# A change to a kernel

A Trainium2 kernel in raw Bass. Each change is traced through the code before it is run; then its result is given, and at the end why.

## The inputs

From the reference program:

~~~python
kernel_name = 'mk_audio_tower_d1_tok_audfeat256_r4_3b5fea'
~~~

The reference program's inputs, by name, type and shape:

~~~text
x: float32 [4, 750, 128]
L0_tok_kernel: float32 [3, 128, 64]
L0_tok_bias: float32 [64]
L0_tok_beta: float32 [64]
L0_tok_moving_mean: float32 [64]
L0_tok_moving_var: float32 [64]
L0_attn_Wqkv: float32 [64, 1536]
L0_attn_bqkv: float32 [1536]
L0_attn_W0: float32 [512, 64]
L0_attn_b0: float32 [64]
L0_ffn_w1s: float32 [255, 64]
L0_ffn_b1s: float32 [255]
L0_ffn_w2s: float32 [255, 64, 64]
L0_ffn_b2s: float32 [255, 64]
~~~

## The kernel

This version passes the check below. Parts that the changes do not touch are left out, as marked.

~~~python
from contextlib import ExitStack
import numpy as np
import concourse.bass as bass
from concourse import mybir
B, NIN, CIN = 4, 750, 128
TAPS, D = 3, 64
N = NIN - TAPS + 1
H = 8
NPAIR = H // 2
DEPTH = 8
NODES = 2 ** DEPTH - 1
LEAVES = 2 ** (DEPTH - 1)
P = 128
NT = -(-N // P)
# ... lines 15 to 24 left out
TT = B * NT
XP = 125
XB = NIN // XP
# ... lines 28 to 37 left out
G = 32
OVG = 96
STAT = LEAVES * G
SLOTS = STAT + OVG * G
ST_TILES, OV_TILES = STAT // P, OVG * G // P
F_TILES = ST_TILES + OV_TILES
C_ONE, C_H, C_ID = D, D + 1, 2 * D + 1
RW = C_ID + 1
# ... lines 46 to 51 stand in the diff
LOWN = T6 + 2 ** 6 + 2
LOWZ = 2
LOW = ((T03, (0, 1, 2, 3)), (T45, (4, 5)), (T6, (6,)))
def tower(nc, x, k_tok, bias, beta, mean, var, Wqkv, bqkv, W0, b0, w1s, b1s, w2s, b2s, rows, hbuf, out):
    f32, f16, bf16, i32, u32 = (mybir.dt.float32, mybir.dt.float16, mybir.dt.bfloat16,
                                mybir.dt.int32, mybir.dt.uint32)
    ALU = mybir.AluOpType
    ACT = mybir.ActivationFunctionType
    X = mybir.AxisListType.X
    ctx = ExitStack()
    with ctx:
        def sb(name, shape, dt=f32):
            return ctx.enter_context(nc.sbuf_tensor(name, shape, dt))
        def sem(name):
            return ctx.enter_context(nc.semaphore(name))
# ... lines 67 to 84 left out
        xT = pre[:, 3072:3072 + B * NIN // 2].bitcast(bf16).rearrange("p (r n) -> p r n", r=B)
        hn = pre[:, 4608:6144].rearrange("p (b t d) -> p b t d", b=B, t=NT)
        gT = pre[:, 3072:3072 + TH].bitcast(bf16)
        mT, Ct, Xt = [pre[:, 3072 + TH * n:3072 + TH * (n + 1)].bitcast(f16) for n in (1, 2, 3)]
# ... lines 89 to 102 left out
        zrow = sb("zrow", [P, RW])
# ... lines 104 to 122 left out
        ones = sb("ones", [P, P], bf16)
        sel = sb("sel", [P, 2])
        valid = sb("valid", [P, NT])
        nm = sb("nm", [P, 4, 2 * NT])
        sm = sb("sm", [P, 4, 2 * NT])
        at = sb("at", [P, 8, 2 * NT])
        ln1 = sb("ln1", [P, 2, 4, NT])
# ... lines 130 to 135 stand in the diff
        one16 = sb("one16", [P, 2], f16)
        ogi = sb("ogi", [P, 2], i32)
        (c_thr, c_jm, c_j32, c_last, c_new, c_cap, c_d0, c_d1, c_cnt, c_grp, c_on, c_dn, c_up, c_end, c_w, c_n1, c_a,
         c_mid, c_new0) = [slice(n, n + 1) for n in range(19)]
        col = sb("col", [P, 19])
        db = sb("db", [P, 2], bf16)
        pathb = sb("pathb", [P, LEAVES], bf16)
        pathr = sb("pathr", [P, LEAVES], bf16)
        pth = sb("pth", [P, 3, LEAVES])
        giota = sb("giota", [P, LEAVES])
        ind = sb("ind", [P, OVG], bf16)
        gw = sb("gw", [P, 4, DEPTH])
        warm = sb("warm", [1, 1])
        lamf = sb("lamf", [1, OVG])
        lami = sb("lami", [1, OVG // 2], i32)
        lam4 = sb("lam4", [1, OVG // 4], i32)
        lamq = sb("lamq", [1, OVG], i32)
# ... lines 153 to 174 left out
        (s_par, s_w, s_bq, s_w0, s_w1, s_b1, s_tab, s_low, s_fill, s_id, s_segs) = [
            sem(n) for n in ("params_in", "wqkv_in", "bq_in", "w0_in", "w1_in",
                             "b1_in", "table_in", "low_table_in", "rows_filled", "consts_ready", "rows_written")]
        (s_sgn, s_xtp, s_xtc, s_cv, s_h, s_hn, s_sum, s_rs, s_xn, s_hi, s_xhl, s_xhp, s_xhT, s_wh, s_wq, s_bnb, s_kq,
         s_hb) = [sem(n) for n in (
            "signs", "x_blocks_T", "x_blocks_copied", "conv_done", "bn_scaled", "h_ready", "ln_sums", "ln_rstd", "ln_x",
            "x_hi", "x_lo", "xhat_T", "xhat_copied", "wq_hi", "wq_split", "bn_rows", "kq_ready", "h_plus_b0")]
        (s_full, s_fa, s_fd, s_score, s_exp, s_first, s_pf, s_max, s_qc, s_kc, s_lo, s_prod, s_mhi, s_ch, s_cl, s_cb) = [sem(n) for n in (
            "bank_filled", "bank_freed_by_act", "bank_freed_by_dve", "scores", "exps", "first_qk_out", "first_qk", "maxima", "qk_hi_q", "qk_hi_k", "qk_lo", "qk_prod",
            "vw0_hi", "bias_row_hi", "bias_row_lo", "bias_rows")]
        s_hw = [sem(f"h_rows_written{g}") for g in range(B)]
        s_hr = [sem(f"h_rows_in{b}") for b in range(B)]
        s_xin = [sem(f"x_in{b}") for b in range(B)]
# ... lines 188 to 198 stand in the diff
        vs, ps_, as_ = sem("vector_step"), sem("pool_step"), sem("scalar_step")
        def chain(engine, s):
            n = [0]
            def link(ins):
                n[0] += 1
                ins.then_inc(s, 1)
                engine.wait_ge(s, n[0])
            return link
        NU = B * NPAIR
        AHEAD = 2
        LASTB = NU - NPAIR
        FIRST = [("xb", 2), ("xb", 3), ("cv", 1)]
        def fills(u, i):
            b, ph = u // NPAIR - 1, u % NPAIR
# ... lines 213 to 217 left out
            f += {(0, 2): [("wt", 0)], (0, 8): [("wm", 0)], (0, 10): [("wt", 1)], (1, 1): [("xh", 1)],
                  (1, 8): [("wm", 1)], (1, 10): [("wt", 2)], (1, 11): [("cv", 2)], (2, 8): [("wm", 2)], (2, 9): [("cb", 0)],
                  (2, 11): [("cv", 3)], (3, 8): [("xh", 2)], (3, 10): [("w1", 0)], (4, 6): [("xh", 3)]}.get((u, i), [])
            if 0 <= b < B - 1 and ph < 2 and i in (7, 9, 11):
                f.append(("yt", b, 3 * ph + (i - 7) // 2))
            if u == NU - 2:
                f += {7: [("yq", 0)], 9: [("yq", 1)], 11: [("yq", 2)]}.get(i, [])
            if u == NU - 1:
                f += {5: [("t", b, 0)], 6: [("t", b, 1)], 7: [("L", b, 0)], 8: [("L", b, 1)], 9: [("yp", u - 1, 0)],
                      10: [("A", b, 0)], 11: [("yp", u - 1, 1)]}.get(i, [])
            if (u, i) == (7, 11):
                f.append(("pc", 0))
# ... lines 230 to 237 stand in the diff
                      (1, 3): [("L", b, 1)], (1, 4): [("sl", b - 1)], (1, 5): [("A", b, 0)], (1, 6): [("A", b, 1)],
                      (2, 0): [("pf", b)], (2, 2): [("sl", b)]}.get((ph, i), [])
            return f
        ZERO_AT, ZPARTS = 5, 5
        assert LEAVES * E1 % ZPARTS == 0
        CENTERED = {0: 1, 2: 2, 3: 3}
        NORMED = {(0, 8): 1, (3, 1): 2, (4, 1): 3}
# ... lines 245 to 255 left out
        STEPS = [(u, i) for u in range(NU + NPAIR) for i in range(2 * NT)]
        order, freed = list(FIRST), {}
# ... lines 258 to 266 left out
        freed.update({f: (s_fd, n + 1) for n, f in enumerate(by_dve)})
        def full(f):
            return s_full, number[f] + 1
        def zone(f):
            return E[number[f] % 2]
# ... lines 272 to 279 left out
        def _(sp):
# ... lines 281 to 317 left out
            for w in range(NU):
# ... lines 319 to 322 left out
                for half_ in range(2):
                    if half_:
                        sp.wait_ge(s_lo, 2 * w + 1)
                    dst = slice(half_ * D, (half_ + 1) * D)
                    for a in range(2):
                        src = slice(a * D, (a + 1) * D)
                        sp.dma_start(qst[dst, r, a, 0:N], hl[src, c, 0, half_, 0:N]).then_inc(s_st[r], 16)
                sp.wait_ge(s_lo, 2 * w + 2)
                for half_ in range(2):
                    dst = slice(half_ * D, (half_ + 1) * D)
# ... lines 333 to 347 left out
                if w == 5:
                    sp.dma_start(rows.rearrange("(t p) c -> p t c", p=P),
                                 zrow[:].unsqueeze(1).to_broadcast([P, F_TILES, RW])).then_inc(s_fill, 16)
# ... lines 351 to 379 left out
            sp.wait_ge(s_goff, 1)
# ... lines 381 to 391 left out
        def _(pool):
# ... lines 393 to 400 left out
            pool.sem_inc(s_id, 1)
# ... lines 402 to 408 left out
            pool.sem_inc(s_bnp, 1)
# ... lines 410 to 439 left out
            pool.sem_inc(s_id, 1)
            def x_lo(b):
                pool.wait_ge(s_hi, b + 1)
                gp.tensor_tensor(xhl[:, b % 2, :, 1, :], xn[:, b % 2], xhl[:, b % 2, :, 0, :],
                                 ALU.subtract).then_inc(s_xhl, 1)
# ... lines 445 to 449 left out
            def h_bias(b):
# ... lines 451 to 454 left out
                gp.tensor_tensor(hv, hv, b0r[0:XP].unsqueeze(1).to_broadcast([XP, NT, D]), ALU.add).then_inc(s_hb, 1)
# ... lines 456 to 465 left out
            def path_matrix():
# ... lines 467 to 472 left out
                for lv in range(1, DEPTH):
                    link(gp.affine_select(out=col[:, c_w], in_=col[:, c_w], compare_op=ALU.is_ge,
                                          fill=float(LEAVES // 2 ** lv), base=2 ** lv - 2, pattern=[[0, 1]],
                                          channel_multiplier=-1))
                link(gp.tensor_tensor(col[:, c_a], col[:, c_n1], col[:, c_w], ALU.mult))
                link(gp.tensor_scalar(col[:, c_a], col[:, c_a], -float(LEAVES), 1.0, ALU.add, ALU.mult))
                link(gp.tensor_scalar(col[:, c_mid], col[:, c_w], 0.5, 0.0, ALU.mult, ALU.add))
                link(gp.tensor_tensor(col[:, c_mid], col[:, c_mid], col[:, c_a], ALU.add))
                link(gp.tensor_tensor(col[:, c_end], col[:, c_w], col[:, c_a], ALU.add))
                for n, (c, f) in enumerate(((c_a, -1.0), (c_mid, 2.0), (c_end, -1.0))):
                    link(gp.tensor_scalar(pth[:, n, :], giota[:], col[:, c], f, ALU.is_ge, ALU.mult))
                link(gp.tensor_tensor(pth[:, 0, :], pth[:, 0, :], pth[:, 1, :], ALU.add))
                link(gp.tensor_tensor(pth[:, 0, :], pth[:, 0, :], pth[:, 2, :], ALU.add))
                link(gp.affine_select(out=pathb[:], in_=pth[:, 0, :], compare_op=ALU.is_ge, fill=0.0, base=LEAVES - 2,
                                      pattern=[[0, LEAVES]], channel_multiplier=-1))
                link(gp.tensor_scalar(pathr[:], pathb[:], 0.5, 1.0, ALU.is_ge, ALU.mult))
                pool.sem_inc(s_path, 1)
            def w1_columns(t, n):
                return t[0:E1].rearrange("p (e o) -> p e o", o=E1)[:, n, D]
            def leaf_columns():
# ... lines 493 to 495 left out
                link(gp.tensor_copy(w1_columns(w7, slice(0, LEAVES)), w1T[:, LEAVES - 1:NODES]))
                pool.sem_inc(s_wc, 1)
            def low_columns():
                for e0, lvs in LOW:
                    m, k = 2 ** lvs[-1], len(lvs)
                    for i, lv in enumerate(lvs):
                        n = 2 ** lv
                        last = gp.tensor_copy(
                            w1_columns(wlow, slice(e0 + i, e0 + m * k, k)).rearrange("p (n r) -> p n r", n=n),
                            w1T[:, n - 1:2 * n - 1].unsqueeze(2).to_broadcast([E1, n, m // n]))
                link(last)
                pool.sem_inc(s_wc, 1)
            def part_lo(kind, w):
# ... lines 509 to 515 left out
                gp.tensor_tensor(hl[:, c, n, 1, 0:N], (q32, k32)[n][:, c, 0:N], hl[:, c, n, 0, 0:N],
                                 ALU.subtract).then_inc(s_lo, 1)
            def qk_prod(w):
                if w == 0:
                    pool.wait_ge(*full(("xb", B - 1)))
                if w >= 3:
                    pool.wait_ge(*full(("d", w - 3)))
                gp.tensor_tensor(qk[:, w % 3, 0:N], q32[:, w % 2, 0:N], k32[:, w % 2, 0:N],
                                 ALU.mult).then_inc(s_prod, 1)
# ... lines 525 to 528 left out
            def add_heads(b, t):
                k = NT * b + t
                pool.wait_ge(s_wyv, k + 1)
# ... lines 532 to 537 left out
                gp.tensor_tensor(hv, hv, pw[:, 0:D], ALU.add).then_inc(s_hy, 1)
            def add_two():
                pool.wait_ge(s_wyv, NT * (B - 1) + 3)
# ... lines 541 to 545 left out
                gp.tensor_tensor(hv, hv, pw[:, :, D:P], ALU.add).then_inc(s_hy, 1)
                pool.wait_ge(s_hy, NT * (B - 1) + 1)
            def add_pair(w):
                pool.wait_ge(s_wyv, NT * (B - 1) + 5)
# ... lines 550 to 552 left out
                gp.tensor_tensor(hv, hv, pw[:, :, 1, :], ALU.add).then_inc(s_hy, 1)
                pool.wait_ge(s_hy, NT * (B - 1) + 2)
            def ln2_squares(b):
                pool.wait_ge(s_h2, b + 1)
                bt = slice(b * NT, (b + 1) * NT)
                link(gp.tensor_scalar(ln2[:, 2, :], ln2[:, 0, :], -1.0 / D, 0.0, ALU.mult, ALU.add))
                link(gp.tensor_tensor(cent[:, 0], xrow[:, bt, C_H:C_ID],
                                      ln2[:, 2, :].unsqueeze(2).to_broadcast([P, NT, D]), ALU.add))
                gp.tensor_tensor(sq[:], cent[:, 0], cent[:, 0], ALU.mult).then_inc(s_c2, 1)
            def ln2_rstd(b):
                pool.wait_ge(s_ss2, b + 1)
                link(gp.tensor_scalar(ln2[:, 2, :], ln2[:, 1, :], 1.0 / D, LN_EPS, ALU.mult, ALU.add))
                link(gp.tensor_tensor(ln2[:, 3, :], ln2[:, 2, :], half[:, 0:NT], ALU.pow))
            def ln2_x(b):
                bt = slice(b * NT, (b + 1) * NT)
                gp.tensor_tensor(xrow[:, bt, 0:D], cent[:, 0],
                                 ln2[:, 3, :].unsqueeze(2).to_broadcast([P, NT, D]), ALU.mult).then_inc(s_xh2, 1)
            def scatter(t, slots, done):
# ... lines 571 to 576 stand in the diff
                pool.wait_ge(s_slot, b + 1)
                for t in range(b * NT, (b + 1) * NT):
                    scatter(t, slot, s_segs)
            part_lo("q", 1)
            part_lo("k", 1)
            qk_prod(0)
            qk_prod(1)
            link(gp.memset(xrow[:, :, C_H:C_ID], 0.0))
            pool.sem_inc(s_id, 1)
            rstd1(1)
            for u in range(NU + NPAIR):
                b, ph = u // NPAIR - 1, u % NPAIR
                if u in (3, 4):
                    x_lo(u - 1)
                if 0 <= b < B - 1 and ph == 3:
# ... lines 592 to 599 left out
                if u == 2:
                    rstd1(2)
                    path_matrix()
                if u == 3:
                    rstd1(3)
                    h_bias(0)
                    h_bias(1)
                if ZERO_AT <= u < ZERO_AT + ZPARTS:
                    pool.wait_ge(s_prod, u + AHEAD + 1)
                    leaf_zeros(u - ZERO_AT)
                if u == ZERO_AT + ZPARTS:
                    leaf_columns()
# ... lines 612 to 623 stand in the diff
                if u == NU - 1:
                    add_pair(u - 1)
                if u == NU:
                    ln2_rstd(B - 1)
                    pool.sem_inc(s_rs2, 1)
            own_slots(B - 2)
            own_slots(B - 1)
# ... lines 631 to 633 left out
            pool.wait_ge(s_goff, 1)
            groups = pool.value_load(nact[0:1, 0:1], min_val=0, max_val=OVG)
# ... lines 636 to 657 left out
        def _(pe):
            mm = nc.tensor.matmul
            pe.wait_ge(s_id, 1)
            def take(f):
                if number[f] >= 2:
                    pe.wait_ge(*freed[order[number[f] - 2]])
                return zone(f)
# ... lines 665 to 687 left out
            for n in range(2):
                last = mm(Z[3][:, 512 + n * D:512 + (n + 1) * D], bnp[:, n:n + 1].to_broadcast([D, P]), idf[0:D, 0:D],
# ... lines 690 to 695 left out
            def project(kind, w, part, z):
                b, j = divmod(w, NPAIR)
# ... lines 698 to 706 left out
            def diagonal(w, n):
# ... lines 708 to 713 left out
                z = zone(("d", w)) if w < NU - 1 else Z[0]
# ... lines 715 to 717 left out
                if n == 2:
                    last.then_inc(s_full if w < NU - 1 else s_dl, 1)
# ... lines 720 to 777 left out
            def x2_T(b, n):
                z = take(("t", b, n))
                pe.wait_ge(s_xh2, b + 1)
# ... lines 781 to 784 left out
            def path_counts():
                z = take(("pc", 0))
                pe.wait_ge(s_path, 1)
                mm(z[:, 0:1], pathr[:], ones[:, 0:1], start=True, stop=True).then_inc(s_full, 1)
# ... lines 789 to 798 left out
            def group_prefix(b):
                z = take(("pf", b))
                pe.wait_ge(s_dg, b + 1)
# ... lines 802 to 805 left out
            def slots(b):
                z = take(("sl", b))
                pe.wait_ge(s_xt, b + 1)
                pe.wait_ge(s_vn, b + 1)
# ... lines 810 to 892 left out
            pe.wait_ge(*freed["sl", B - 1])
            mm(Z[3][0:32, 512:512 + OVG], ones[:, 0:32], ind[:], start=True, stop=True).then_inc(s_lam, 1)
# ... lines 895 to 928 left out
            def overflow_products(k, leaves):
# ... lines 930 to 932 left out
                for g in range(4):
# ... lines 934 to 940 left out
                    leaf = nc.tensor.snap(own & LEAVES - 1 if g < 3 else own)
# ... lines 942 to 954 left out
            pe.wait_ge(s_goff, 1)
# ... lines 956 to 958 left out
            pe.wait_ge(s_wc, 2)
# ... lines 960 to 965 left out
            groups = pe.value_load(nact[0:1, 0:1], min_val=0, max_val=OVG)
# ... lines 967 to 974 left out
        def _(act):
# ... lines 976 to 983 left out
            def w_hi(g):
                if g == 0:
                    act.wait_ge(s_w, 32)
                gs = slice(g * H * D, (g + 1) * H * D)
                sc_.copy(wq[:, 0, gs].rearrange("p (h d) -> p h d", h=H),
                         wst[:, gs].rearrange("p (d h) -> p h d", h=H)).then_inc(s_wh, 1)
            def x_hi(b):
                act.wait_ge(s_xn, b + 1)
                if b >= 2:
                    act.wait_ge(*(full(("xh", b - 2)) if b > 2 else (s_xhp, 1)))
# ... lines 994 to 1007 left out
            def qk_out(kind, w, part, z):
                b, j = divmod(w, NPAIR)
# ... lines 1010 to 1013 left out
                for c in PARTS[part]:
                    g = (base + c) % 3
                    bv = (bq8 if kind == "q" else bq)[:, g * NPAIR + j:g * NPAIR + j + 1]
# ... lines 1017 to 1024 left out
            def v_bias_rows():
                act.wait_ge(*full(("cb", 0)))
                sc_.copy(c32[:, 0, :], zone(("cb", 0))[0:3, 0:H * D]).then_inc(s_fa, 1)
# ... lines 1028 to 1033 left out
            def take(f):
# ... lines 1035 to 1038 left out
                act.wait_ge(*full(f))
                z = zone(f)
                if kind in "qk":
                    qk_out(*f, z).then_inc(s_fa, 1)
                elif kind == "xb":
                    x_copy(f[1], z).then_inc(s_fa, 1)
                elif kind == "xh":
                    xhat_copy(f[1], z).then_inc(s_fa, 1)
                elif kind == "wt":
                    if f[1]:
                        act.wait_ge(*full(("wm", f[1] - 1)))
                    sc_.copy(wvT, z[0:D, 0:H * D].rearrange("p (h c) -> p h c", h=H).unsqueeze(2).to_broadcast(
                        [D, H, 2, D])).then_inc(s_fa, 1)
                elif kind == "w1":
                    act.wait_ge(s_id, 2)
                    sc_.mul(w1T[0:D, NODES:256], idf[0:D, 0:1], 0.0)
                    sc_.copy(w1T[0:D, 0:NODES], z[0:D, 0:NODES]).then_inc(s_fa, 1)
                else:
                    _, b, n = f
                    if b:
                        act.wait_ge(*full(("L", b - 1, n)))
                    sc_.copy(xT2[:, TH * n:TH * n + TH], z[0:E1, 0:TH]).then_inc(s_fa, 1)
            def exps(u, i):
# ... lines 1062 to 1068 stand in the diff
            def diag_exp(w):
                act.wait_ge(s_dd, w + 1)
                av = at[0:XP, w % 8]
                sc_.activation(av, av, ACT.Exp).then_inc(s_ex, 1)
            def table_zeros():
                act.wait_ge(s_score, 2 * NT * NU)
                m = LOWN * E1 // LOWZ
                for n in range(LOWZ):
                    sc_.copy(wlow[D:P, n * m:(n + 1) * m], zrow[D:P, 0:1].to_broadcast([D, m])).then_inc(s_zl, 1)
                sc_.copy(xsT[D:P].rearrange("p r c -> p (r c)"), zrow[D:P, 0:1].to_broadcast([D, 1536])).then_inc(s_zl, 1)
            def vw0_hi(g):
                act.wait_ge(*full(("wm", g)))
                sc_.copy(mw[:, 0, g * H * D:(g + 1) * H * D], zone(("wm", g))[:, 0:H * D]).then_inc(s_mhi, 1)
# ... lines 1082 to 1101 left out
            for u in range(NU + NPAIR):
                for i in range(2 * NT):
# ... lines 1104 to 1113 left out
                    if 1 <= u <= NU and i == (4 if u < NU else 0):
                        diag_exp(u - 1)
# ... lines 1116 to 1124 left out
            def gates(k, y):
# ... lines 1126 to 1130 left out
                sc_.activation(w, w, ACT.Gelu).then_inc(s_gelu, 1)
            def weigh_first(k):
                act.wait_ge(s_gelu, k + 1)
# ... lines 1134 to 1147 left out
            act.wait_ge(s_goff, 1)
            groups = act.value_load(nact[0:1, 0:1], min_val=0, max_val=OVG)
            for m in range(ST_TILES // 4, F_TILES // 4):
                with act.If(groups > 4 * (4 * m - ST_TILES)):
                    for k in range(4 * m, 4 * m + 4):
                        if k >= ST_TILES + 2:
                            act.wait_ge(s_wy, k - 1)
                        for g in range(4):
                            act.wait_ge(s_y, banks(k) + g + 1)
                            yw = yv[g * G:(g + 1) * G, k % 2].rearrange("p h l o -> p (h l o)")
                            sc_.copy(yw[:, E1:DEPTH * E1], OWN[g][0:G, 0:7 * E1]).then_inc(s_yv, 1)
# ... lines 1159 to 1166 left out
        def _(dve):
            v = nc.vector
            link = chain(dve, vs)
            def signs(b):
                dve.wait_ge(s_xin[b], 16)
                v.tensor_scalar(sgn[:, b * XB:(b + 1) * XB, :], xin[:, b * XB:(b + 1) * XB, :], 0.0, 0.5,
                                ALU.is_ge, ALU.subtract).then_inc(s_sgn, 1)
            signs(0)
            dve.wait_ge(s_par, 16 * 5)
            v.tensor_scalar(kq[:], kk[:], 0.0, 0.5, ALU.is_ge, ALU.subtract).then_inc(s_kq, 1)
            signs(1)
            def center(b, n, z):
                hv = hn[:, b]
                c, l = cent[:, b % 2], ln1[:, b % 2]
                if n == 0:
                    dve.wait_ge(*(full(("cv", b)) if b else (s_cv, 1)))
# ... lines 1183 to 1186 left out
                    v.tensor_tensor(hv, cv, bn[:, 0:1, :].to_broadcast([P, NT, D]), ALU.mult).then_inc(done[0], 1)
                    dve.wait_ge(*done)
                elif n == 1:
                    v.tensor_tensor(hv, hv, bn[:, 1:2, :].to_broadcast([P, NT, D]), ALU.add).then_inc(s_hn, 1)
                    dve.wait_ge(s_hn, b + 1)
                elif n == 2:
                    link(v.tensor_reduce(l[:, 0, :], hv, X, ALU.add))
                    link(v.tensor_scalar(l[:, 0, :], l[:, 0, :], -1.0 / D, None, ALU.mult))
                elif n == 3:
                    link(v.tensor_tensor(c, hv, l[:, 0, :].unsqueeze(2).to_broadcast([P, NT, D]), ALU.add))
                elif n == 4:
                    link(v.tensor_tensor(sq[:], c, c, ALU.mult))
                else:
                    link(v.tensor_reduce(l[:, 1, :], sq[:], X, ALU.add))
                    v.tensor_scalar(l[:, 2, :], l[:, 1, :], 1.0 / D, LN_EPS, ALU.mult, ALU.add).then_inc(s_sum, 1)
# ... lines 1202 to 1205 left out
            def first_lo(kind):
                n = "qk".index(kind)
                dve.wait_ge((s_qc, s_kc)[n], 1)
                v.tensor_tensor(hl[:, 0, n, 1, 0:N], (q32, k32)[n][:, 0, 0:N], hl[:, 0, n, 0, 0:N],
                                ALU.subtract).then_inc(s_lo, 1)
            def normalise(b):
# ... lines 1212 to 1215 left out
                v.tensor_tensor(xn[:, b % 2], cent[:, b % 2], l[:, 3, :].unsqueeze(2).to_broadcast([P, NT, D]),
                                ALU.mult).then_inc(s_xn, 1)
# ... lines 1218 to 1220 left out
            for g in range(3):
                dve.wait_ge(s_wh, g + 1)
                gs = slice(g * H * D, (g + 1) * H * D)
                v.tensor_tensor(wq[:, 1, gs].rearrange("p (h d) -> p h d", h=H),
                                wst[:, gs].rearrange("p (d h) -> p h d", h=H),
                                wq[:, 0, gs].rearrange("p (h d) -> p h d", h=H), ALU.subtract).then_inc(s_wq, 1)
            dve.wait_ge(s_bq, 32)
            for a in range(2):
                hs = slice(a * D, (a + 1) * D)
                ins = v.tensor_copy(bq[hs, :].rearrange("p (g j) -> p g j", g=3), bqn[hs, :, a::2])
            link(ins)
            v.tensor_scalar(bq8[:], bq[:], D ** -0.5, None, ALU.mult).then_inc(s_bq8, 1)
# ... lines 1233 to 1245 left out
            def diag_shift(w):
                dve.wait_ge(s_max, 2 * NT * (w + 1))
                dve.wait_ge(*(full(("d", w)) if w < NU - 1 else (s_dl, 1)))
                z = zone(("d", w)) if w < NU - 1 else Z[0]
                v.tensor_tensor(at[0:XP, w % 8], z[0:XP, 0:2 * NT], nm[0:XP, w % 4], ALU.add).then_inc(s_dd, 1)
                dve.wait_ge(s_dd, w + 1)
                if w < NU - 1:
# ... lines 1253 to 1264 stand in the diff
                w0 = NPAIR * b % 8
                av = at[0:XP, w0:w0 + NPAIR, :].rearrange("p j (a t) -> p t j a", a=2)[:, t].unsqueeze(3).to_broadcast(
                    [XP, NPAIR, 2, D])
                v.tensor_tensor(prod[0:XP, k % 4].rearrange("p (j a o) -> p j a o", j=NPAIR, a=2),
                                zone(("yt", b, t))[0:XP].rearrange("p (j a o) -> p j a o", j=NPAIR, a=2),
                                av, ALU.mult).then_inc(s_wyv, 1)
                dve.wait_ge(s_wyv, k + 1)
# ... lines 1272 to 1278 stand in the diff
                ts = slice(2 * n, 2 * n + 2)
                w0 = LASTB % 8
                av = at[0:XP, w0:w0 + 2, :].rearrange("p j (a t) -> p t (j a)", a=2)[:, ts].unsqueeze(3).to_broadcast(
                    [XP, 2, 4, D])
                v.tensor_tensor(two_prod[0:XP, ts].rearrange("p t (h o) -> p t h o", o=D),
                                zone(("yq", n))[0:XP].rearrange("p (t h o) -> p t h o", t=2, o=D),
                                av, ALU.mult).then_inc(s_wyv, 1)
                dve.wait_ge(s_wyv, k + 1)
# ... lines 1287 to 1293 stand in the diff
                ts = slice(4 * n, min(4 * n + 4, NT))
                m = ts.stop - ts.start
                av = at[0:XP, w % 8].rearrange("p (a t) -> p t a", a=2)[:, ts].unsqueeze(3).to_broadcast([XP, m, 2, D])
                v.tensor_tensor(pair_prod[0:XP, w % 2, ts],
                                zone(("yp", w, n))[0:XP, 0:m * P].rearrange("p (t a o) -> p t a o", t=m, a=2),
                                av, ALU.mult).then_inc(s_wyv, 1)
                dve.wait_ge(s_wyv, k + 1)
                dve.sem_inc(s_fd, 1)
            def last_heads(w):
                hv = xrow[0:XP, TT - NT:TT, C_H:C_ID]
                pw = pair_prod[0:XP, w % 2]
                dve.wait_ge(s_hy, NT * (B - 1) + 2)
                link(v.tensor_tensor(hv, hv, pw[:, :, 0, :], ALU.add))
                v.tensor_tensor(hv, hv, pw[:, :, 1, :], ALU.add).then_inc(s_hy, 1)
            def vw0_lo(g):
                dve.wait_ge(s_mhi, g + 1)
                gs = slice(g * H * D, (g + 1) * H * D)
                v.tensor_tensor(mw[:, 1, gs], zone(("wm", g))[:, 0:H * D], mw[:, 0, gs],
                                ALU.subtract).then_inc(s_fd, 1)
            def path_threshold():
                dve.wait_ge(*full(("pc", 0)))
                v.tensor_scalar(col[:, c_thr], zone(("pc", 0))[:, 0:1], -0.5, None, ALU.add).then_inc(s_fd, 1)
            def right_turns(b, n):
                dve.wait_ge(*full(("L", b, n)))
                if b:
                    dve.wait_ge(*full(("A", b - 1, n)))
                v.tensor_scalar(gT[:, n * TH:(n + 1) * TH], zone(("L", b, n))[:, 0:TH], 0.0, None,
                                ALU.is_gt).then_inc(s_fd, 1)
            def leaf_of_token(b, n):
                dve.wait_ge(*full(("A", b, n)))
                if n == 0:
                    dve.wait_ge(*freed["pc", 0])
                    if b:
                        dve.wait_ge(*full(("sl", b - 1)))
                v.tensor_scalar(mT[:, n * TH:(n + 1) * TH], zone(("A", b, n))[:, 0:TH], col[:, c_thr], None,
                                ALU.is_ge).then_inc(s_fd, 1)
            def leaf_ranks(b):
                dve.wait_ge(*freed["A", b, 1])
                v.memset(mT[:, 2 * HALF - 1:4 * HALF:2 * HALF], 0.0).then_inc(s_mt, 1)
# ... lines 1333 to 1339 stand in the diff
                link(v.tensor_scalar(ogi[:, 1:2], ogi[:, 0:1], 5, None, ALU.arith_shift_right))
                link(v.tensor_copy(col[:, c_on], ogi[:, 1:2]))
                link(v.tensor_tensor(col[:, c_dn], col[:, c_on], col[:, c_grp], ALU.subtract))
                v.tensor_copy(db[:, 0:1], col[:, c_dn])
                link(v.tensor_copy(db[:, 1:2], col[:, c_grp]))
                dve.sem_inc(s_dg, 1)
            def rank_of_token(b):
                v.tensor_tensor(Xt, Ct, mT, ALU.mult).then_inc(s_xt, 1)
            def old_terms():
                v.tensor_scalar(col[:, c_cap], col[:, c_grp], float(G), float(G + 1), ALU.mult, ALU.add)
                v.tensor_tensor(leaf[:, 1:2], col[:, c_jm], col[:, c_cnt], ALU.add)
                link(v.tensor_scalar(leaf[:, 2:3], col[:, c_cnt], -1.0, float(G + 1), ALU.mult, ALU.add))
                link(v.tensor_tensor(leaf[:, 3:4], col[:, c_cap], col[:, c_cnt], ALU.subtract))
                v.tensor_copy(col[:, c_cnt], col[:, c_new0])
                link(v.tensor_copy(col[:, c_grp], col[:, c_on]))
            def group_slots(b):
                dve.wait_ge(*full(("pf", b)))
                z = zone(("pf", b))
                link(v.tensor_scalar(col[:, c_new], z[:, 0:1], float(G), float(STAT + 1), ALU.mult, ALU.add))
                link(v.tensor_copy(col[:, c_end], z[:, 1:2]))
                if b == B - 1:
                    link(v.tensor_copy(nact[:], z[0:1, 2:3]))
                dve.sem_inc(s_fd, 1)
                v.scalar_tensor_tensor(ind[:], giota[:, 0:OVG], col[:, c_end], ind[:], ALU.is_ge, ALU.add)
                link(v.tensor_tensor(col[:, c_new], col[:, c_new], col[:, c_cap], ALU.subtract))
                v.tensor_tensor(leaf[:, 4:5], col[:, c_last], col[:, c_j32], ALU.subtract)
                link(v.tensor_tensor(leaf[:, 5:6], col[:, c_new], col[:, c_last], ALU.subtract))
                if b:
                    dve.wait_ge(*full(("sl", b - 1)))
                link(v.tensor_copy(leaf16[:, 0, :], leaf[:]))
                v.tensor_tensor(leaf16[:, 1, :], leaf[:], leaf16[:, 0, :], ALU.subtract).then_inc(s_vn, 1)
# ... lines 1371 to 1376 stand in the diff
                z = zone(("sl", b))[0:XP, 0:6 * NT].rearrange("p (t c) -> p t c", c=6)
                e = beyond[0:XP, :, 0:2]
                link(v.tensor_copy(slf[0:XP], z[:, :, 0]))
                link(v.tensor_tensor(e, slf[0:XP].unsqueeze(2).to_broadcast([XP, NT, 2]), z[:, :, 2:4], ALU.is_ge))
                link(v.tensor_tensor(e, e, z[:, :, 4:6], ALU.mult))
                link(v.tensor_reduce(slf[0:XP], beyond[0:XP], X, ALU.add))
                v.tensor_tensor(slf[0:XP], slf[0:XP], z[:, :, 1], ALU.add).then_inc(s_fd, 1)
                dve.wait_ge(*freed["sl", b])
                v.tensor_copy(slot[0:XP, bt], slf[0:XP]).then_inc(s_slot, 1)
            def take(f):
                kind = f[0]
                if kind == "cv":
                    center(f[1], 0, zone(f))
                elif kind == "wm":
                    vw0_lo(f[1])
                elif kind == "d":
                    diag_shift(f[1])
                elif kind == "yt":
                    weigh_heads(f[1], f[2])
                elif kind == "yq":
                    weigh_two(f[1])
                elif kind == "yp":
                    weigh_pair(f[1], f[2])
                elif kind == "pc":
                    path_threshold()
                elif kind == "L":
                    right_turns(f[1], f[2])
# ... lines 1404 to 1410 stand in the diff
                dve.wait_ge(s_hy, NT * (b + 1) if b < B - 1 else NT * b + 3)
                bt = slice(b * NT, (b + 1) * NT)
                v.tensor_reduce(ln2[:, 0, :], xrow[:, bt, C_H:C_ID], X, ALU.add).then_inc(s_h2, 1)
            def ln2_sumsq(b):
                dve.wait_ge(s_c2, b + 1)
                v.tensor_reduce(ln2[:, 1, :], sq[:], X, ALU.add).then_inc(s_ss2, 1)
            def ln2_last():
                bt = slice((B - 1) * NT, TT)
                dve.wait_ge(s_h2, B)
                link(v.tensor_scalar(ln2[:, 2, :], ln2[:, 0, :], -1.0 / D, None, ALU.mult))
                link(v.tensor_tensor(cent[:, 0], xrow[:, bt, C_H:C_ID],
                                     ln2[:, 2, :].unsqueeze(2).to_broadcast([P, NT, D]), ALU.add))
                link(v.tensor_tensor(sq[:], cent[:, 0], cent[:, 0], ALU.mult))
                v.tensor_reduce(ln2[:, 1, :], sq[:], X, ALU.add).then_inc(s_ss2, 1)
            def ln2_last_x():
                bt = slice((B - 1) * NT, TT)
                dve.wait_ge(s_rs2, 1)
                v.tensor_tensor(xrow[:, bt, 0:D], cent[:, 0],
                                ln2[:, 3, :].unsqueeze(2).to_broadcast([P, NT, D]), ALU.mult).then_inc(s_xh2, 1)
            for u in range(NU + NPAIR):
                b, ph = u // NPAIR - 1, u % NPAIR
                for i in range(2 * NT):
                    if u < NU:
                        maxima(u, i)
                    if u == 0 and i == 0:
                        center(1, 0, zone(("cv", 1)))
# ... lines 1437 to 1444 left out
                    if (u, i) == (3, 2):
                        dve.wait_ge(s_ch, 1)
                        v.tensor_tensor(c32[:, 1, :], c32[:, 0, :], cb[0:3, :], ALU.subtract).then_inc(s_cl, 1)
                    if 1 <= u <= NU and i == (7 if u < NU else 1):
                        diag_weights(u - 1)
                    if 0 <= b < B - 1 and (ph, i) == (2, 9):
                        ln2_sums(b)
                    if 0 <= b < B - 1 and (ph, i) == (3, 1):
                        ln2_sumsq(b)
# ... lines 1454 to 1464 stand in the diff
                        last_heads(NU - 1)
                        ln2_sums(B - 1)
                        ln2_last()
                        leaf_counts(B - 2)
                        old_terms()
                        ln2_last_x()
                        rank_of_token(B - 2)
                    if u == NU + 1 and i == 8:
                        leaf_ranks(B - 1)
                        leaf_counts(B - 1)
                        rank_of_token(B - 1)
                        old_terms()
            dve.wait_ge(s_lam, 1)
            lz = Z[3][0:1, 512:512 + OVG]
# ... lines 1479 to 1481 left out
            link(v.scalar_tensor_tensor(lami[:], lamf[:, 1::2], float(LEAVES), lamf[:, 0::2], ALU.mult, ALU.add))
            link(v.tensor_scalar(lam4[:], lami[:, 1::2], 14, None, ALU.logical_shift_left))
            v.tensor_tensor(lam4[:], lam4[:], lami[:, 0::2], ALU.bitwise_or).then_inc(s_goff, 1)
            def weigh(k):
                dve.wait_ge(s_gelu, k + 1)
                w = wy[:, k % 2].rearrange("p (h l o) -> p h l o", h=2, o=D)
                gv = gw[:, k % 4].rearrange("p (h l) -> p h l", h=2).unsqueeze(3).to_broadcast([P, 2, 4, D])
                if k >= ST_TILES:
                    v.tensor_tensor(w, yv[:, k % 2, :, :, 0:D], gv, ALU.mult).then_inc(s_wy, 1)
                    return
                y = y_bank(k)
                v.tensor_tensor(w[:, 1], y[:, 1, :, 0:D], gv[:, 1], ALU.mult).then_inc(s_wy, 1)
# ... lines 1494 to 1508 left out
            dve.wait_ge(s_goff, 1)
            groups = dve.value_load(nact[0:1, 0:1], min_val=0, max_val=OVG)
# ... lines 1511 to 1529 left out
    rows = nc.dram_tensor("sorted_rows", (SLOTS, RW), _mybir.dt.float32).ap()
# ... lines 1531 to 1535 left out
~~~

## The check

Each version is built for the chip and then run in the instruction-level simulator with its race detector on. The run must end, and the outputs must be finite and agree with the reference within bounds. A version can fail by a data race, a semaphore race, a deadlock, NaN or inf, wrong values, a read of memory that it has not written, or a refusal by the build. The simulator fills memory that was never written with NaN and refuses most reads of bytes that still belong to an earlier tile.

## Change 1, to the kernel above

~~~diff
--- before.py
+++ after.py
@@ -46,6 +46,7 @@
 E1 = D + 1
 TH = 3 * HALF
 BIG = 1 << 20
+ROUND = 1.5 * 2.0 ** 23
 LN_EPS, BN_EPS = 1e-5, 1e-3
 T03, T45 = 0, 4 * 2 ** 3
 T6 = T45 + 2 * 2 ** 5
@@ -130,6 +131,7 @@
         ln2 = sb("ln2", [P, 4, NT])
         slot = sb("slot", [P, TT], i32)
         slf = sb("slf", [P, NT])
+        slz = sb("slz", [P, NT, 6])
         beyond = sb("beyond", [P, NT, 3])
         leaf = sb("leaf", [P, 6])
         leaf16 = sb("leaf16", [P, 2, 6], f16)
@@ -188,11 +190,11 @@
         s_xsr = [sem(f"rows_in{r}") for r in range(NX)]
         s_outr = [sem(f"out_written{r}") for r in range(NO)]
         s_st = [sem(f"stacks_in{r}") for r in range(3)]
-        (s_dl, s_dd, s_ex, s_at, s_wyv, s_hy, s_h2, s_c2, s_ss2, s_xh2, s_mt, s_gelu) = [sem(n) for n in (
-            "last_diagonal", "diag_shifted", "diag_exp", "at_ready", "av_weighted", "av_added", "h2_sums", "ln2_squares", "ln2_sumsq",
+        (s_dl, s_dd, s_ex, s_rc, s_atp, s_at, s_wyv, s_hy, s_h2, s_c2, s_ss2, s_xh2, s_mt, s_gelu) = [sem(n) for n in (
+            "last_diagonal", "diag_shifted", "diag_exp", "sums_inverted", "at_by_pool", "at_by_vector", "av_weighted", "av_added", "h2_sums", "ln2_squares", "ln2_sumsq",
             "xhat2_ready", "leaf_of_token", "gelu_done")]
-        (s_path, s_thr, s_dg, s_vn, s_xt, s_lam, s_goff, s_slot, s_rs2, s_wc) = [sem(n) for n in (
-            "path_matrix", "path_thresholds", "new_groups", "group_slots", "slot_terms", "group_leaf", "group_offsets",
+        (s_path, s_thr, s_rk, s_gc, s_sc, s_dg, s_vn, s_xt, s_lam, s_goff, s_slot, s_rs2, s_wc) = [sem(n) for n in (
+            "path_matrix", "path_thresholds", "leaf_ranks", "group_columns", "slot_columns", "new_groups", "group_slots", "slot_terms", "group_leaf", "group_offsets",
             "slots", "ln2_rstd", "w1_columns")]
         (s_b0, s_bnp, s_bn, s_bq8, s_z7, s_zl, s_abs, s_xp, s_xc, s_y, s_yv, s_y0, s_wa, s_wy, s_sl, s_yo, s_yov) = [sem(n) for n in (
             "b0_in", "bn_by_feature", "bn_ready", "q_bias_ready", "w7_zeros", "low_zeros", "gate_abs", "xs_T", "xsT_copied", "y_ready", "y_moved", "root_moved", "weighted_by_act", "weighted", "levels_summed", "rows_out", "overflow_rows_out")]
@@ -230,8 +232,8 @@
             if 0 <= b < B - 2 and ph == 3:
                 f += {7: [("t", b, 0)], 8: [("t", b, 1)], 9: [("L", b, 0)], 10: [("L", b, 1)]}.get(i, [])
             if 1 <= b < B - 1:
-                f += {(0, 8): [("A", b - 1, 0)], (0, 10): [("A", b - 1, 1)], (1, 10): [("pf", b - 1)],
-                      (2, 9): [("sl", b - 1)]}.get((ph, i), [])
+                f += {(0, 8): [("A", b - 1, 0)], (0, 10): [("A", b - 1, 1)], (2, 2): [("pf", b - 1)],
+                      (3, 2): [("sl", b - 1)]}.get((ph, i), [])
             if b == B - 1:
                 f += {(0, 0): [("A", b - 1, 1)], (0, 1): [("yp", NU - 1, 0)], (0, 2): [("yp", NU - 1, 1)],
                       (0, 8): [("pf", b - 1)], (1, 0): [("t", b, 0)], (1, 1): [("t", b, 1)], (1, 2): [("L", b, 0)],
@@ -571,6 +573,56 @@
                 gp.indirect_dma_start(rows, bass.IndirectOffsetOnAxis(slots[0:XP, t:t + 1].bitcast(u32), 0),
                                       xrow[0:XP, t, :], None, bounds_check=SLOTS - 1,
                                       oob_is_err=False).then_inc(done, 16)
+            def weights(w):
+                pool.wait_ge(s_rc, w + 1)
+                pool.wait_ge(s_ex, w + 1)
+                gp.tensor_tensor(at[0:XP, w % 8], at[0:XP, w % 8], sm[0:XP, w % 4], ALU.mult).then_inc(s_atp, 1)
+                pool.wait_ge(s_atp, w + 1)
+            def leaf_terms(b):
+                pool.wait_ge(s_rk, b + 1)
+                if b:
+                    pool.wait_ge(s_slot, b)
+                link(gp.tensor_tensor(col[:, c_new0], col[:, c_cnt], Ct[:, NIN - 1:NIN], ALU.add))
+                link(gp.tensor_scalar(col[:, c_on], col[:, c_new0], -1.0, float(G - 1), ALU.add, ALU.max))
+                link(gp.tensor_scalar(col[:, c_on], col[:, c_on], 0.5 - G / 2, 1.0 / G, ALU.add, ALU.mult))
+                link(gp.tensor_scalar(col[:, c_on], col[:, c_on], ROUND, 1.0, ALU.add, ALU.mult))
+                link(gp.tensor_scalar(col[:, c_on], col[:, c_on], -ROUND, 1.0, ALU.add, ALU.mult))
+                link(gp.tensor_tensor(col[:, c_dn], col[:, c_on], col[:, c_grp], ALU.subtract))
+                link(gp.tensor_copy(db[:, 0:1], col[:, c_dn]))
+                link(gp.tensor_copy(db[:, 1:2], col[:, c_grp]))
+                pool.sem_inc(s_dg, 1)
+                gp.tensor_tensor(Xt, Ct, mT, ALU.mult).then_inc(s_xt, 1)
+                pool.wait_ge(s_xt, b + 1)
+                link(gp.tensor_scalar(col[:, c_cap], col[:, c_grp], float(G), float(G + 1), ALU.mult, ALU.add))
+                link(gp.tensor_tensor(leaf[:, 1:2], col[:, c_jm], col[:, c_cnt], ALU.add))
+                link(gp.tensor_scalar(leaf[:, 2:3], col[:, c_cnt], -1.0, float(G + 1), ALU.mult, ALU.add))
+                link(gp.tensor_tensor(leaf[:, 3:4], col[:, c_cap], col[:, c_cnt], ALU.subtract))
+                link(gp.tensor_copy(col[:, c_cnt], col[:, c_new0]))
+                link(gp.tensor_copy(col[:, c_grp], col[:, c_on]))
+            def group_terms(b):
+                pool.wait_ge(s_gc, b + 1)
+                link(gp.tensor_tensor(col[:, c_new], col[:, c_new], col[:, c_cap], ALU.subtract))
+                link(gp.tensor_tensor(leaf[:, 4:5], col[:, c_last], col[:, c_j32], ALU.subtract))
+                link(gp.tensor_tensor(leaf[:, 5:6], col[:, c_new], col[:, c_last], ALU.subtract))
+                if b:
+                    pool.wait_ge(*full(("sl", b - 1)))
+                link(gp.tensor_copy(leaf16[:, 0, :], leaf[:]))
+                gp.tensor_tensor(leaf16[:, 1, :], leaf[:], leaf16[:, 0, :], ALU.subtract).then_inc(s_vn, 1)
+                pool.wait_ge(s_vn, b + 1)
+                link(gp.tensor_scalar(col[:, c_up], col[:, c_dn], 0.0, 1.0, ALU.is_gt, ALU.mult))
+                link(gp.tensor_tensor(col[:, c_up], col[:, c_up], leaf[:, 5:6], ALU.mult))
+                link(gp.tensor_tensor(col[:, c_last], col[:, c_last], col[:, c_up], ALU.add))
+            def slot_terms(b):
+                bt = slice(b * NT, (b + 1) * NT)
+                pool.wait_ge(s_sc, b + 1)
+                e, z = beyond[0:XP], slz[0:XP]
+                for n in range(2):
+                    link(gp.tensor_tensor(e[:, :, n], z[:, :, 0], z[:, :, 2 + n], ALU.subtract))
+                    link(gp.tensor_scalar(e[:, :, n], e[:, :, n], 0.0, 1.0, ALU.is_ge, ALU.mult))
+                    link(gp.tensor_tensor(e[:, :, n], e[:, :, n], z[:, :, 4 + n], ALU.mult))
+                link(gp.tensor_tensor(slf[0:XP], z[:, :, 1], e[:, :, 0], ALU.add))
+                link(gp.tensor_tensor(slf[0:XP], slf[0:XP], e[:, :, 1], ALU.add))
+                gp.tensor_copy(slot[0:XP, bt], slf[0:XP]).then_inc(s_slot, 1)
             def own_slots(b):
                 if b == 0:
                     pool.wait_ge(s_fill, 16)
@@ -612,12 +664,19 @@
                 if u == 7:
                     h_bias(2)
                     h_bias(3)
+                if 1 <= u <= LASTB:
+                    weights(u - 1)
+                if 1 <= b < B - 1 and ph == 1:
+                    leaf_terms(b - 1)
+                if 1 <= b < B - 1 and ph == 2:
+                    group_terms(b - 1)
                 if 0 <= b < B - 1 and ph < 2:
                     for t in range(3 * ph, 3 * ph + 3):
                         add_heads(b, t)
                 if 0 <= b < B - 1 and ph == 2:
                     ln2_squares(b)
                 if b >= 1 and ph == 3 and b < B - 1:
+                    slot_terms(b - 1)
                     own_slots(b - 1)
                 if u == NU - 2:
                     add_two()
@@ -1062,7 +1121,7 @@
                 n = 2 * NT * u + i
                 act.wait_ge(s_max, n + 1)
                 if i == 0 and u >= 4:
-                    act.wait_ge(s_at, u - 3)
+                    act.wait_ge(s_atp, u - 3)
                 z = Z[n % 3][0:XP, 0:N]
                 sc_.activation(z, z, ACT.Exp, bias=nm[0:XP, u % 4, i:i + 1],
                                accum_out=sm[0:XP, u % 4, i:i + 1]).then_inc(s_exp, 1)
@@ -1253,12 +1312,16 @@
                     dve.sem_inc(s_fd, 1)
             def diag_weights(w):
                 dve.wait_ge(s_exp, 2 * NT * (w + 1))
-                link(v.reciprocal(sm[0:XP, w % 4], sm[0:XP, w % 4]))
+                inverse = v.reciprocal(sm[0:XP, w % 4], sm[0:XP, w % 4])
+                if w < LASTB:
+                    inverse.then_inc(s_rc, 1)
+                    return
+                link(inverse)
                 dve.wait_ge(s_ex, w + 1)
                 v.tensor_tensor(at[0:XP, w % 8], at[0:XP, w % 8], sm[0:XP, w % 4], ALU.mult).then_inc(s_at, 1)
             def weigh_heads(b, t):
                 k = NT * b + t
-                dve.wait_ge(s_at, NPAIR * (b + 1))
+                dve.wait_ge(s_atp, NPAIR * (b + 1))
                 dve.wait_ge(*full(("yt", b, t)))
                 if k >= 4:
                     dve.wait_ge(s_hy, k - 3)
@@ -1272,7 +1335,7 @@
                 dve.sem_inc(s_fd, 1)
             def weigh_two(n):
                 k = NT * (B - 1) + n
-                dve.wait_ge(s_at, LASTB + 2)
+                dve.wait_ge(s_at, 2)
                 dve.wait_ge(*full(("yq", n)))
                 if n == 0:
                     dve.wait_ge(s_hy, NT * (B - 1))
@@ -1287,7 +1350,7 @@
                 dve.sem_inc(s_fd, 1)
             def weigh_pair(w, n):
                 k = NT * (B - 1) + 3 + 2 * (w - LASTB - 2) + n
-                dve.wait_ge(s_at, w + 1)
+                dve.wait_ge(s_at, w - LASTB + 1)
                 dve.wait_ge(*full(("yp", w, n)))
                 if n == 0:
                     dve.wait_ge(s_hy, NT * (B - 1) + 1)
@@ -1333,7 +1396,9 @@
                 dve.wait_ge(s_mt, b + 1)
                 if b:
                     dve.wait_ge(*full(("sl", b - 1)))
-                link(v.tensor_tensor_scan(Ct, ones[:, 0:1].to_broadcast([P, NIN]), mT, zrow[:, 0:1], ALU.mult, ALU.add))
+                v.tensor_tensor_scan(Ct, ones[:, 0:1].to_broadcast([P, NIN]), mT, zrow[:, 0:1], ALU.mult,
+                                     ALU.add).then_inc(s_rk, 1)
+                dve.wait_ge(s_rk, b + 1)
             def leaf_counts(b):
                 link(v.tensor_tensor(col[:, c_new0], col[:, c_cnt], Ct[:, NIN - 1:NIN], ALU.add))
                 link(v.tensor_scalar(ogi[:, 0:1], col[:, c_new0], -1.0, float(G - 1), ALU.add, ALU.max))
@@ -1371,6 +1436,22 @@
                 dve.wait_ge(s_vn, b + 1)
                 link(v.tensor_scalar(col[:, c_up], col[:, c_dn], 0.0, leaf[:, 5:6], ALU.is_gt, ALU.mult))
                 link(v.tensor_tensor(col[:, c_last], col[:, c_last], col[:, c_up], ALU.add))
+            def group_columns(b):
+                dve.wait_ge(*full(("pf", b)))
+                z = zone(("pf", b))
+                dve.wait_ge(s_xt, b + 1)
+                link(v.tensor_scalar(col[:, c_new], z[:, 0:1], float(G), float(STAT + 1), ALU.mult, ALU.add))
+                link(v.tensor_copy(col[:, c_end], z[:, 1:2]))
+                dve.sem_inc(s_fd, 1)
+                link(v.scalar_tensor_tensor(ind[:], giota[:, 0:OVG], col[:, c_end], ind[:], ALU.is_ge, ALU.add))
+                dve.sem_inc(s_gc, 1)
+            def slot_columns(b):
+                dve.wait_ge(*full(("sl", b)))
+                if b:
+                    dve.wait_ge(s_slot, b)
+                v.tensor_copy(slz[0:XP], zone(("sl", b))[0:XP, 0:6 * NT].rearrange("p (t c) -> p t c", c=6)).then_inc(s_sc, 1)
+                dve.wait_ge(s_sc, b + 1)
+                dve.sem_inc(s_fd, 1)
             def slots(b):
                 bt = slice(b * NT, (b + 1) * NT)
                 dve.wait_ge(*full(("sl", b)))
@@ -1404,7 +1485,12 @@
                 elif kind == "A":
                     leaf_of_token(f[1], f[2])
                 elif kind == "pf":
-                    group_slots(f[1])
+                    if f[1] < B - 2:
+                        group_columns(f[1])
+                    else:
+                        group_slots(f[1])
+                elif f[1] < B - 2:
+                    slot_columns(f[1])
                 else:
                     slots(f[1])
             def ln2_sums(b):
@@ -1454,11 +1540,6 @@
                     if 1 <= b < B - 1:
                         if (ph, i) == (1, 1):
                             leaf_ranks(b - 1)
-                        if (ph, i) == (1, 3):
-                            leaf_counts(b - 1)
-                        if (ph, i) == (1, 5):
-                            rank_of_token(b - 1)
-                            old_terms()
                     if (u, i) == (NU, 1):
                         leaf_ranks(B - 2)
                     if u == NU and i == 8:
~~~

### Trace

1. The hunks, in order.
 - `ROUND = 1.5 * 2.0 ** 23`.
 - New SBUF tensor `slz` [P, NT, 6], 144 bytes per partition.
 - New semaphores `s_rc`, `s_atp`, `s_rk`, `s_gc`, `s_sc`.
 - Fills: `pf` b-1 moves from (1,10) to (2,2), `sl` b-1 from (2,9) to (3,2).
 - Pool gains `weights`, `leaf_terms`, `group_terms`, `slot_terms`, called in its unit loop.
 - Act `exps` waits `s_atp` in place of `s_at`.
 - `diag_weights` on Vector stops after the reciprocal for w < LASTB.
 - `weigh_heads` waits `s_atp` in place of `s_at`; `weigh_two` and `weigh_pair` have new wait counts.
 - `leaf_ranks` increments `s_rk`.
 - Vector gains `group_columns` and `slot_columns`, and `take` dispatches to them for batches below B-2.
 - The Vector calls of `leaf_counts`, `rank_of_token` and `old_terms` for b-1 are removed.

2. Constants: B=4, NU=16, NPAIR=4, LASTB=12, NT=6, XP=125. Units 8..11 have b=1, units 12..15 have b=2. Pool therefore handles batches 0 and 1; batches 2 and 3 keep the Vector routines.

3. Softmax weights. Pool runs `weights(u - 1)` for u=1..12, so w=0..11, and `s_atp` ends at 12. Act waits `s_atp >= u - 3`: 1 at u=4, 8 at u=11, 12 at u=15. All are reachable, and each covers the last reader of `sm[u % 4]`. `s_at` now counts only w=12..15: `weigh_two` needs 2 (w=12, 13), and `weigh_pair` needs w-11, which is 3 and 4. The counts close.

4. Is `at[w % 8]` safe? Pool waits `s_rc` and `s_ex` at w+1. The next writer of slot 0 is `diag_shift(8)`, around unit 9; Vector passed `dve.wait_ge(s_atp, NPAIR * (b + 1))` for batch 0 in unit 4. Slots 4..7, rewritten for w=12..15, are covered by the wait for 8 in unit 8. Closed.

5. New dependence: Vector in unit 4, near i=7, waits `s_atp >= 4`, which Pool supplies in the same unit after its projection work. The projection fill positions (lines 213-217) and Pool's lines 592-599 are left out, so a cycle can be neither shown nor excluded. In the printed order `weights` stands before `add_heads`, so the `s_wyv` waits do not close one.

6. Group arithmetic. `c_on` becomes max(cnt-1, 31), then (x - 15.5)/32. For x = 32q + r this is q + (r - 15.5)/32, within 0.485 of q. Adding and subtracting ROUND in two fp32 writes rounds to q, equal to the old shift by 5. Closed.

7. `leaf_terms` orders. It waits `s_rk`; the scan for b=1 waited `full(("sl", 0))`, so PE has finished with `Xt`. `leaf_of_token(1, 0)` also waits `full(("sl", 0))`, and PE's `slots` waits `s_xt`, so `mT` is safe. `db` for b=1 follows Pool's wait on `s_gc` 1, after PE's `pf` 0. Closed.

8. `group_columns` rewrites `c_new` for b=1 only after `s_xt >= 2`, which Pool reaches after `group_terms(0)`. Pool's late writes of `c_last` in `group_terms(1)` precede `ln2_squares(2)` on Pool with linked waits. Vector waits `s_c2` 3 in `ln2_sumsq(2)`, before `group_slots(2)`. The hand-over of `s_dg`, `s_xt`, `s_vn`, `s_slot` to Vector is ordered the same way or through `s_hy`. Closed.

9. Legality: the new Pool operands `col`, `Ct`, `mT`, `leaf`, `leaf16`, `slz`, `beyond`, `slf`, `slot`, `at`, `sm` are SBUF. The Trainium skill's PSUM page forbids Pool any PSUM operand; `slot_columns` and `group_columns` read PSUM on Vector and copy. Closed.

10. `slot_terms` against the old `slots`. The old lines: `e = beyond[0:XP, :, 0:2]`, then `v.tensor_reduce(slf[0:XP], beyond[0:XP], X, ALU.add)`, then plus `z[:, :, 1]`. `beyond` is [P, NT, 3], so the old sum has three terms: two computed and `beyond[:, :, 2]`, preset elsewhere. The new lines add `z1 + e0` and then `e1`. The third term is dropped. Is it zero?

11. What a normal token needs. With z0 = rank and z1 = jm + cnt + rank, a rank at `c_cap - cnt` gives jm - j32 + STAT + 1 + G*prefix. Taking the separate column `c_jm` as j32 - 1, this is exactly the group's first slot. No constant is missing for normal tokens, so the third term would be zero there.

12. What a padding token needs. NIN=750 but N=748: NT*XP=750 places hold two padding tokens per batch. `v.memset(mT[:, 2 * HALF - 1:4 * HALF:2 * HALF], 0.0)` zeroes two columns of `mT` (TH = 3*HALF = 375, HALF = 125: columns 249 and 499). For these columns `Xt = Ct * mT` is 0, and the slot products, taken as products with `mT` and `Xt`, are 0. Hence z0..z5 = 0, e = (0 >= 0)*0 = 0, and slot = 0 + `beyond[:, :, 2]`.

13. Who drops the padding rows? `scatter` sends all `slots[0:XP, t:t + 1]` with `bounds_check=SLOTS - 1, oob_is_err=False`: a slot out of range is skipped. `BIG = 1 << 20` exceeds SLOTS = 7168 and cannot be held in the f16 `leaf16`, so the third `beyond` column is the place for it. Its setting line is left out, but the three-wide reduction and the silent bounds check have no other printed purpose. Without it, padding tokens of batches 0 and 1 go to slot 0, a real slot of leaf 0.

14. Consequence. Four padding rows land on row 0 of `rows`. Those of batch 1 are issued after batch 0's scatter, whose first token in leaf 0 holds rank 1 and slot 0. That token's row, with its index in `C_ID`, is replaced. If outputs are placed by `C_ID`, nothing writes that token's row of `out`, and never-written memory holds NaN in the simulator. Were `out` prefilled, the result would instead be wrong values. Several DMAs also write row 0 without an order; the DMA page of the Trainium skill says two DMAs through one engine are not ordered. The existing scatters into `rows` are unordered too, so whether the detector resolves the indices is open.

15. Weighing. The semaphore counts and buffer hand-overs close; the same-unit wait of step 5 is only possible trouble. The dropped third term of `beyond` acts on every schedule. The likeliest first sign is a token row of the output left unwritten, hence NaN, with finite wrong values next. The forecast is a failure with NaN in the output.

Verdict before the run: it produces NaN or inf (chance of passing: 14 in 100).

### Result

The version failed with a data race.

~~~text
RaceCondition: Single-core race (core 0)
WRITE(sorted_rows) without proper synchronization with prior op WRITE(sorted_rows) that updates rows_written to 16, but this WRITE only waited on rows_written >= 0. Both are SDMA packets (numbered per (queue, engine) ring, over the whole run, in the order their producers registered them): prior is packet #0 on SWDGE queue 0 (qPoolDynamic) engine 3; current is packet #1 on SWDGE queue 0 (qPoolDynamic) engine 9: different SDMA engines of one queue, and nothing but a waited semaphore orders packets across engines. Remedy: wait the earlier DMA's semaphore before issuing the later one, or keep ever [cut]
Prior Instruction I-1071 :  PL DMACopy out=[dt.float32@sorted_rows_set:[[130, 7168], [1, 130]]] in=[dt.float32@xrow_set:[[3120, 125], [1, 130]], dt.uint32@slot_set:[[24, 125], [1, 1]], R[Pool_val_7167_1069]] queue=qPoolDynamic mode=Copy oob_is_err=False cce_op=AluOpType.bypass single_packet=False ant_dge_precooked=False  update:S[rows_written]+=16
Current Instruction I-1074 :  PL DMACopy out=[dt.float32@sorted_rows_set:[[130, 7168], [1, 130]]] in=[dt.float32@xrow_set+130:[[3120, 125], [1, 130]], dt.uint32@slot_set+1:[[24, 125], [1, 1]], R[Pool_val_7167_1072]] queue=qPoolDynamic mode=Copy oob_is_err=False cce_op=AluOpType.bypass single_packet=False ant_dge_precooked=False  update:S[rows_written]+=16
~~~

## Trying a fix

Step 13 found it: without `beyond[:, :, 2]`, padding tokens get slot 0. Column 249 falls in t=1, place 124, so current write I-1074 (`slot_set+1`) likely hits the row that prior write I-1071 (t=0) wrote, with `rows_written` unwaited. `slot_terms` must add the term.

~~~diff
--- before.py
+++ after.py
@@ -623,4 +623,5 @@
                 link(gp.tensor_tensor(slf[0:XP], z[:, :, 1], e[:, :, 0], ALU.add))
                 link(gp.tensor_tensor(slf[0:XP], slf[0:XP], e[:, :, 1], ALU.add))
+                link(gp.tensor_tensor(slf[0:XP], slf[0:XP], e[:, :, 2], ALU.add))
                 gp.tensor_copy(slot[0:XP, bt], slf[0:XP]).then_inc(s_slot, 1)
             def own_slots(b):
~~~

The three-term sum of the old `slots` is restored, so padding rows should again go out of bounds and the scatters write distinct rows. The new link is counted by `chain` and takes no space. The preset of `beyond[:, :, 2]` is a left-out line, so its order before Pool's read is only likely. A later race in the hand-over to Vector for batch 2 may have been hidden by this early failure. Chance of passing: 82 in 100.

The patched version passed the check.

The pass confirms that the dropped third term caused the race and that no later race was hidden behind it; the patched version was not run on a chip. The patch cures the fault, adds no wait between scatters and gives up no part of the change: Pool still computes these slots. Which rows collided, and the value and setting of `beyond[:, :, 2]`, rest on left-out lines and stay likely.

## Why change 1 failed

The deciding rule comes from the scatter code and from the message's own remedy: scatters that increment `s_segs` with no wait between them are free of a race only while their rows are distinct. Before the change the three-wide reduction in `slots` kept them so. A chip can be harmed too (not run): two writes to one row may land in either order, and a padding row that lands last replaces the token's row.

The trace in hindsight. Steps 10 to 13 reached the cause. Step 14 left "whether the detector resolves the indices is open", after which step 15 ranked NaN first.

The printed code narrowed that question. `scatter` issues the DMAs of a batch into `rows` with no wait between them, and the kernel before the change passes the race detector. A detector that took the whole of `rows` for each scatter would have refused that kernel, so it either goes by the rows actually named or does not compare such scatters at all, and the result shows that it compares them. A duplicated row is then a race, reported at the second scatter, before any output is read.

The NaN forecast also assumed that nothing else writes the lost token's row of `out`, which step 14 itself left unsettled.

Step 5 left a same-unit wait as possible trouble. The patched version keeps those lines and ends, so no such deadlock occurs in that run.

To carry over. When a routine that computes scatter slots is rewritten, check that every added term survives, above all one that pushes padding rows out of bounds. If the scatters are unordered and pass only because their rows are distinct, a duplicated row is met as a race before wrong output.
